# A change to a kernel

A Trainium2 kernel in raw Bass. Each change is traced through the code before it is run; then its result is given, and at the end why.

## The inputs

The reference program's inputs, by name, type and shape:

~~~text
x: float32 [64, 128, 256]
adj: int32 [64, 128, 128]
L0_gnn_ln1_g: float32 [256]
L0_gnn_ln1_b: float32 [256]
L0_gnn_ln2_g: float32 [256]
L0_gnn_ln2_b: float32 [256]
L0_gnn_wq: float32 [256, 256]
L0_gnn_bq: float32 [256]
L0_gnn_wk: float32 [256, 256]
L0_gnn_bk: float32 [256]
L0_gnn_wv: float32 [256, 256]
L0_gnn_bv: float32 [256]
L0_gnn_wo: float32 [256, 256]
L0_gnn_bo: float32 [256]
L0_gnn_w1: float32 [256, 1024]
L0_gnn_b1: float32 [1024]
L0_gnn_w2: float32 [1024, 256]
L0_gnn_b2: float32 [256]
L1_gnn_Wq: float32 [256, 256]
L1_gnn_Wk: float32 [256, 256]
L1_gnn_Wv: float32 [256, 256]
L1_gnn_Wo: float32 [256, 256]
L1_gnn_bo: float32 [256]
L1_gnn_gamma: float32 [256]
L1_gnn_beta: float32 [256]
~~~

## The kernel

This version passes the check below. Parts that the changes do not touch are left out, as marked.

~~~python
import concourse.bass as bass
from concourse import mybir
from contextlib import ExitStack
GRAPHS, NODES, D = 64, 128, 256
HEADS = 8
HD = D // HEADS
HIDDEN = 4 * D
PER = 4
GROUPS = GRAPHS // PER + 1
TOK = PER * NODES
KT = D // 128
HT = HIDDEN // 128
HPT = 128 // HD
WARM = 10
EPS = 1e-5
# ... lines 16 to 19 left out
ALL = slice(None)
def size(g):
    return 2 if isinstance(g, int) and g in (0, GROUPS - 1) else PER
def pairs(g):
    return range(size(g) // 2)
def graph0(g):
    return 0 if isinstance(g, int) and g == 0 else PER * g - 2
def pair0(g):
    return 0 if isinstance(g, int) and g == 0 else 2 * g - 1
def ln0(g):
    return 0 if isinstance(g, int) and g == 0 else 13 * g - 6
def ln_end(g):
    return ln0(g) + 3 * size(g) + 1
def is_last(g):
    return isinstance(g, int) and g == GROUPS - 1
def toks(g):
    return slice(0, NODES * size(g))
def of_pair(q):
    return slice(2 * q, 2 * q + 2)
def build(nc, x, adj, ln1_g, ln1_b, ln2_g, ln2_b, wq, bq, wk, bk, wv, bv, wo, bo, w1, b1, w2, b2,
# ... lines 40 to 42 left out
    def group_of(t, inner, g):
        if isinstance(g, int) and g == 0:
            return t[0:2].rearrange(f"b {inner} -> n b {inner[-1]}")
        if isinstance(g, int) and g == GROUPS - 1:
            return t[GRAPHS - 2:GRAPHS].rearrange(f"b {inner} -> n b {inner[-1]}")
        return t[2:GRAPHS - 2].rearrange(f"(g b) {inner} -> g n b {inner[-1]}", b=PER)[g - 1]
    with ExitStack() as ctx:
        def sb(name, shape, dt=f32):
            return ctx.enter_context(nc.sbuf_tensor(name, shape, dt))
        def sem(name):
            return ctx.enter_context(nc.semaphore(name))
# ... lines 54 to 58 left out
        w2_p = parts("w2", [128, HT, D])
# ... lines 60 to 71 left out
        minus_half = sb("minus_half", [128, PER])
# ... lines 73 to 94 left out
        x1_b2 = sb("x1_b2", [128, PER, D])
        n2T = parts("n2T", [128, KT, TOK])
        hT = parts("hT", [128, HT, TOK])
        x2 = sb("x2", [128, PER, D])
        x2T_f = sb("x2T_f", [128, KT, TOK])
        x2T = parts("x2T", [128, KT, TOK])
        tT = sb("tT", [128, KT, TOK])
        vo = sb("vo", [128, PER, D])
        p1 = sb("p1", [128, PER, NODES])
        p1T = sb("p1T", [128, PER, NODES])
# ... lines 105 to 111 left out
        def home(n, g):
            return (own if is_last(g) else usual)[n]
# ... lines 114 to 117 left out
        raw = {"wk": x1[:, 0:KT, :], "wq": x1[:, KT:2 * KT, :], "wv": square(pen1[:, :, :]),
               "wq1": x2[:, 0:KT, :], "wk1": x2[:, KT:2 * KT, :],
               "wv1": square(p1[:, :, :]), "wo1": square(p1T[:, :, :])}
        raw["wo"] = kT[:, :, 2 * NODES:]
        w1_raw = (flat(x2T_f[:, :, :]), flat(tT[:, :, :]))
        w2_raw = (y[:, :, :], vo[:, :, :])
        l1_T = {"wq1": x1_b2[:, 0:KT, :], "wk1": x1_b2[:, KT:2 * KT, :], "wv1": x2[:, 0:KT, :]}
        bv_cols = x1[:, KT, :].rearrange("p (t n) -> p t n", t=KT)
        lns = {n: dict(stats=sb(f"stats{n}", [128, PER, 6]), mv=sb(f"mv{n}", [128, PER, 2]),
                       ve=sb(f"ve{n}", [128, PER]), rstd=sb(f"rstd{n}", [128, PER])) for n in (1, 2, 3, 4)}
        def ln_of(n, g):
            return lns[4 if n == 3 and is_last(g) else n]
        bank = [ctx.enter_context(nc.psum_tensor(f"bank{i}", [128, 512], f32)) for i in range(8)]
        av_bank, wo_bank = 0, 1
        up_bank = (4, 5, 6, 7)
        down_bank = (4, 5)
        nx_bank, k_bank, q_bank, v_bank = (6, 7), (5, 6), (5, 4), (6, 5)
        x2_bank, t_bank, s1_bank, vo_bank = (7, 4), (7, 4), 5, (6, 7)
# ... lines 136 to 147 stand in the diff
        adj_load = sem("adj_load")
        out_store = sem("out_store")
        dve_half, pool_ident = sem("dve_half"), sem("pool_ident")
        pe_cols, dve_cols = sem("pe_cols"), sem("dve_cols")
        act_hi, dve_lo = sem("act_hi"), sem("dve_lo")
# ... lines 153 to 155 left out
        stand_dve, stand_pool = sem("stand_dve"), sem("stand_pool")
# ... lines 157 to 160 left out
        pe_up, pe_down = sem("pe_up"), sem("pe_down")
        pe_x2T = sem("pe_x2T")
        pe_t, pe_vo = sem("pe_t"), sem("pe_vo")
        pe_s1, pe_p1T, pe_av1 = sem("pe_s1"), sem("pe_p1T"), sem("pe_av1")
# ... lines 165 to 170 left out
        act_x2T, act_x2T_hi = sem("act_x2T"), sem("act_x2T_hi")
        act_t, act_vo = sem("act_t"), sem("act_vo")
        act_p1, act_p1T = sem("act_p1"), sem("act_p1T")
        ln_dve = {n: sem(f"ln{n}_dve") for n in (1, 2, 3)}
# ... lines 175 to 177 left out
        dve_n2T = sem("dve_n2T")
        dve_h = sem("dve_h")
        dve_x2 = sem("dve_x2")
        dve_x2T = sem("dve_x2T")
        dve_t, dve_vo = sem("dve_t"), sem("dve_vo")
# ... lines 183 to 188 stand in the diff
        pool_pen1, pool_adj_f = sem("pool_pen1"), sem("pool_adj_f")
        pool_xbo, pool_x1b, pool_x2b = sem("pool_xbo"), sem("pool_x1b"), sem("pool_x2b")
        pool_out = sem("pool_out")
# ... lines 192 to 197 stand in the diff
            def load_x(g):
                if not (isinstance(g, int) and g <= 1):
                    sp.wait_ge(ln_dve[1], ln0(g))
                    sp.wait_ge(pool_xbo, g)
                sp.dma_start(xs[:, 0:size(g), :], group_of(x, "n d", g)).then_inc(x_load, 16)
            def load_adj(g):
                sp.wait_ge(pool_bias, g)
                sp.dma_start(adj_i[:, 0:size(g), :], group_of(adj, "n k", g)).then_inc(adj_load, 16)
            def load_weight(n, dst, src):
                sp.dma_start(dst, src.rearrange("(t p) n -> p t n", p=128)).then_inc(w_load[n], 16)
            def store(g):
                sp.wait_ge(pool_out, 2 * g + 2)
                sp.dma_start(group_of(out, "n d", g), y[:, 0:size(g), :]).then_inc(out_store, 16)
            def load_row(dst, src, signal):
                sp.dma_start(dst[:, :], src.rearrange("(a d) -> a d", a=1).to_broadcast([128, D])).then_inc(signal, 16)
            sp.dma_start(x_bo[:, 0:2, :], group_of(x, "n d", 0)).then_inc(x0_load, 16)
            load_weight("wk", raw["wk"], wk)
            for n, src, k in vectors[4:]:
                sp.dma_start(vec_rows[first_col[n]:first_col[n] + k, :], src.rearrange("(t p) -> t p", p=128)).then_inc(vec_load, 16)
# ... lines 217 to 222 left out
            for t in range(KT):
                sp.dma_start(w1_raw[t], w1[128 * t:128 * t + 128]).then_inc(w_load["w1"], 16)
            for n, src in (("wq1", wq1), ("wk1", wk1), ("wv1", wv1), ("wo1", wo1)):
                sp.dma_start(raw[n], src.rearrange("(t p) n -> p t n", p=128)).then_inc(w_load["l1"], 16)
# ... lines 227 to 235 left out
            with sp.Fori(4, GROUPS - 1) as g:
                load_adj(g)
                load_x(g)
                store(g - 3)
            load_adj(GROUPS - 1)
# ... lines 241 to 252 stand in the diff
            def mm3(out, a, b, first=True, last=True):
                (a_hi, a_lo), (b_hi, b_lo) = a, b
                mm(out, a_hi, b_hi, start=first, stop=False)
                mm(out, a_hi, b_lo, start=False, stop=False)
                return mm(out, a_lo, b_hi, start=False, stop=last)
            def both(p, *index):
                return [part[index] for part in p]
            def nodes(b):
                return slice(128 * b, 128 * b + 128)
            def row(b):
                return slice(D * (b % 2), D * (b % 2) + D)
# ... lines 264 to 267 left out
            def shift_columns(dst, w, b, cols_out):
                for m in range(cols_out):
                    for t in range(KT):
                        last = mm(dst[:, m:m + 1], w(t, m), b[:, t:t + 1], start=(t == 0), stop=(t == KT - 1))
# ... lines 272 to 289 left out
            def shifts_up():
                pe.wait_ge(w_load["w1"], 32)
                shift_columns(bank[7], lambda t, m: w1_raw[t][:, nodes(m)], cols["ln2_b"], HT).then_inc(pe_shift, 1)
# ... lines 293 to 303 left out
            def l1_product(k):
# ... lines 305 to 307 left out
                else:
                    pe.wait_ge(act_l1, 2)
                    pe.wait_ge(dve_h, 6)
# ... lines 311 to 316 left out
            def norm_transpose(g):
# ... lines 318 to 320 left out
                pe.wait_ge(ln_dve[1], ln_end(g))
# ... lines 322 to 325 left out
            def project_k(g, m):
# ... lines 327 to 332 left out
                if m == 1 and not (isinstance(g, int) and g <= 1):
                    pe.wait_ge(act_v, pair0(g) + 1)
# ... lines 335 to 355 left out
            def scores(g, q):
# ... lines 357 to 359 left out
                pe.wait_ge(dve_x1, pair0(g) + q)
# ... lines 361 to 369 left out
            def p_transpose(g, q):
                for r in range(HPT):
                    pe.wait_ge(dve_p, 4 * (pair0(g) + q) + r + 1)
# ... lines 373 to 375 left out
            def attend(g, q):
                pe.wait_ge(act_pT, 2 * (pair0(g) + q) + 2)
                pe.wait_ge(dve_pT, 2 * (pair0(g) + q) + 2)
                pe.wait_ge(act_v, pair0(g) + q + 1)
# ... lines 380 to 385 left out
            def out_project(g, q):
                if isinstance(g, int) and g == 0:
                    pe.wait_ge(dve_wo, 1)
                pe.wait_ge(dve_attn, pair0(g) + q + 1)
# ... lines 390 to 394 left out
            def n2_transpose(g, P, B):
# ... lines 396 to 399 left out
                pe.wait_ge(ln_dve[2], ln_end(g))
# ... lines 401 to 404 left out
            def mlp_up(g, j, A):
                if j == 0:
                    pe.wait_ge(dve_n2T, 2 * g + 2)
                if is_last(g):
                    if j >= 4:
                        pe.wait_ge(dve_h, HT * g + j - 3)
                elif j == 0:
                    pe.wait_ge(act_p1T, g)
                elif j == 1 and A:
                    pe.wait_ge(act_v, pair0(g + 1) + size(g + 1) // 2)
                elif j == 2:
                    pe.wait_ge(dve_y, graph0(g) - 2 if not isinstance(g, int) or g > 1 else graph0(g))
                elif j == 3:
                    pe.wait_ge(dve_y, graph0(g))
                elif j >= 4:
                    pe.wait_ge(dve_h, HT * g + j - 3)
                for t in range(KT):
                    last = mm3(bank[at("up", g)[j % 4]][:, toks(g)], both(w1_p, ALL, t, nodes(j)), both(n2T, ALL, t, toks(g)),
                               t == 0, t == KT - 1)
                last.then_inc(pe_up, 1)
            def mlp_down(g, q):
                if q == 0:
                    pe.wait_ge(dve_h, HT * g + 5)
                for b in (2 * q, 2 * q + 1):
                    for j in range(HT):
                        if b == 0:
                            pe.wait_ge(dve_h, HT * g + j + 1)
# ... lines 432 to 439 stand in the diff
                    last.then_inc(pe_x2T, 1)
            def t_project(g):
                pe.wait_ge(dve_x2T, 2 * g + 2)
                for m in range(KT):
                    for t in range(KT):
                        last = mm3(bank[at("t", g)[m]][:, toks(g)], both(qk1_p, ALL, t, nodes(m)),
                                   both(home("x2T", g), ALL, t, toks(g)),
                                   t == 0, t == KT - 1)
                    last.then_inc(pe_t, 1)
            def scores1(g, P):
# ... lines 450 to 453 left out
                for b in range(size(g)):
                    for t in range(KT):
                        last = mm(bank[at("s1", g)][:, nodes(b)], home("tT", g)[:, t, nodes(b)], home("x2T_f", g)[:, t, nodes(b)],
                                  start=(t == 0), stop=(t == KT - 1))
                last.then_inc(pe_s1, 1)
            def vo_project(g, q, A):
                if isinstance(g, int) and g == 0:
                    pe.wait_ge(dve_lo, SPLIT["vo1"])
                if A:
                    pe.wait_ge(dve_n2T, 2 * g + 3 + q)
                for b in (2 * q, 2 * q + 1):
                    for t in range(KT):
                        last = mm3(bank[at("vo", g)[q]][:, row(b)], both(home("x2T", g), ALL, t, nodes(b)), both(vo1_p, ALL, t),
                                   t == 0, t == KT - 1)
                last.then_inc(pe_vo, 1)
            def p1_transpose(g):
                pe.wait_ge(act_p1, graph0(g) + size(g))
# ... lines 471 to 485 stand in the diff
                first = isinstance(gb, int) and gb == 0
                if first:
                    pe.wait_ge(dve_lo, SPLIT["w1"])
                for j in range(4):
                    if first and j == 3:
                        pe.wait_ge(dve_lo, SPLIT["qk1"])
                    mlp_up(gb, j, A)
                if A:
                    p_transpose(ga, 0)
                if B:
                    mlp_up(gb, 4, A)
                if A:
                    attend(ga, 0)
                if B:
                    mlp_up(gb, 5, A)
                if B:
                    mlp_up(gb, 6, A)
                if A:
# ... lines 504 to 533 left out
                    project_q(gp, 0)
                    project_q(gp, 1, B)
                if A:
                    n2_transpose(ga, P, B)
                if B:
# ... lines 539 to 544 stand in the diff
                    p1_transpose(gb)
                if P and size(gp) > 2:
                    if B:
# ... lines 548 to 554 stand in the diff
                p_transpose(ga, 0)
                mlp_up(gb, 4, True)
                attend(ga, 0)
                mlp_up(gb, 5, True)
                mlp_up(gb, 6, True)
                out_project(ga, 0)
                mlp_up(gb, 7, True)
                mlp_down(gb, 0)
                n2_transpose(ga, False, False)
                mlp_down(gb, 1)
                for j in range(4):
                    mlp_up(ga, j, False)
                x2_transpose(gb)
# ... lines 568 to 585 stand in the diff
            warm(3)
            norm_transpose(0)
            shifts_kq()
            pe.wait_ge(dve_nxT, 2)
            pe.wait_ge(dve_lo, SPLIT["wk"])
# ... lines 591 to 624 left out
        def _(act):
# ... lines 626 to 628 left out
            def identity(dst, src, **kw):
                return run(dst, src, ACT.Identity, **kw)
# ... lines 631 to 653 left out
            def nxT_copy(g):
                for t in range(KT):
                    act.wait_ge(pe_nxT, 2 * g + t + 1)
                    identity(nxT[0][:, t, toks(g)], bank[nx_bank[t]][:, toks(g)]).then_inc(act_nxT, 1)
            def k_copy(g, t):
                act.wait_ge(pe_k, 2 * g + t + 1)
                if t == 0:
                    act.wait_ge(pe_s, pair0(g))
                run(kT[:, t, toks(g)], bank[k_bank[t]][:, toks(g)], ACT.Identity, bias=cols["bk"][:, t:t + 1]).then_inc(act_k, 1)
            def q_copy(g, t):
                act.wait_ge(pe_q, 2 * g + t + 1)
                run(qT[:, t, toks(g)], bank[q_bank[t]][:, toks(g)], ACT.Identity, bias=cols["bq"][:, t:t + 1]).then_inc(act_q, 1)
            def v_copy(g, q):
                act.wait_ge(pe_v, pair0(g) + q + 1)
                act.wait_ge(pe_av, pair0(g) - 1 if q == 0 and not (isinstance(g, int) and g < 2) else pair0(g))
                identity(v[:, of_pair(q), :, :],
                         bank[v_bank[q]][:, :].rearrange("p (b h d) -> p b h d", b=2, h=HEADS)).then_inc(act_v, 1)
            def exps(g, q, r):
                act.wait_ge(dve_s, 4 * (pair0(g) + q) + r + 1)
                for place in range(4):
                    last = run(bank[r][:, NODES * place:NODES * place + NODES], p_s[:, r, place, :], ACT.Exp, scale=-1.0,
                               bias=neg_max[:, r, place:place + 1], accum_out=psum[:, r, place:place + 1])
                last.then_inc(act_p, 1)
            def pT_copy(g, q, r):
                act.wait_ge(pe_pT, 4 * (pair0(g) + q) + r + 1)
# ... lines 679 to 682 left out
            def attn_high(g, q):
                act.wait_ge(pe_av, pair0(g) + q + 1)
                act.wait_ge(pe_wo, pair0(g) + q)
                identity(avT[0][:, :, :], bank[av_bank][:, :].rearrange("p (h n) -> p h n", h=4)).then_inc(act_attn, 1)
            def n2T_copy(g):
                for t in range(KT):
                    act.wait_ge(pe_n2T, 2 * g + t + 1)
                    identity(n2T[0][:, t, toks(g)], bank[at("n2", g)[t]][:, toks(g)]).then_inc(act_n2T, 1)
            def gelu(g, j):
                act.wait_ge(pe_up, HT * g + j + 1)
                h = bank[at("up", g)[j % 4]][:, toks(g)]
                run(h, h, ACT.Gelu, bias=cols["b1"][:, j:j + 1]).then_inc(act_h, 1)
                act.wait_ge(act_h, HT * g + j + 1)
                act.wait_ge(pe_down, pair0(g))
                identity(hT[0][:, j, toks(g)], h).then_inc(act_h_hi, 1)
            def x2T_copy(g):
                for t in range(KT):
                    act.wait_ge(pe_x2T, 2 * g + t + 1)
                    identity(home("x2T_f", g)[:, t, toks(g)], bank[at("x2", g)[t]][:, toks(g)]).then_inc(act_x2T, 1)
            def x2T_high(g):
# ... lines 703 to 708 stand in the diff
            def exps1(g):
                act.wait_ge(dve_s1, g + 1)
                act.wait_ge(dve_r1, g)
                for b in range(size(g)):
                    p = home("p1", g)[:, b, :]
                    run(p, p, ACT.Exp, scale=-1.0, bias=neg_max1[:, b:b + 1],
                        accum_out=sum1[:, b:b + 1]).then_inc(act_p1, 1)
            def vo_copy(g, q=0):
                act.wait_ge(pe_vo, pair0(g) + q + 1)
                run(home("vo", g)[:, of_pair(q), :], bank[at("vo", g)[q]][:, :].rearrange("p (b d) -> p b d", b=2), ACT.Identity).then_inc(act_vo, 1)
            def p1T_copy(g):
                act.wait_ge(pe_p1T, g + 1)
                run(home("p1T", g)[:, 0:size(g), :], bank[at("p1", g)][:, toks(g)].rearrange("p (b n) -> p b n", b=size(g)),
                    ACT.Identity).then_inc(act_p1T, 1)
            def turn(gp, ga, gb):
                P, A, B = gp is not None, ga is not None, gb is not None
                A2 = A and size(ga) > 2
# ... lines 726 to 755 left out
                if B:
                    x2T_copy(gb)
                    x2T_high(gb)
# ... lines 759 to 762 left out
                    t_copy(gb)
                if P:
                    q_copy(gp, 0)
                    q_copy(gp, 1)
                if A:
# ... lines 768 to 778 stand in the diff
                        v_copy(gp, 1)
                    exps(gp, 0, 2)
                    exps(gp, 0, 3)
            def last_turn(ga, gb):
                run(probe[:, :], minus_half[:, 0:1], ACT.Gelu)
# ... lines 784 to 790 left out
                for j in range(5, HT):
# ... lines 792 to 795 left out
                x2T_copy(gb)
                x2T_high(gb)
                for j in range(4, HT):
                    gelu(ga, j)
                t_copy(gb)
# ... lines 801 to 808 stand in the diff
                vo_copy(ga)
                p1T_copy(ga)
            act.wait_ge(dve_half, 1)
            run(probe[:, :], minus_half[:, 0:1], ACT.Exp)
# ... lines 813 to 824 left out
            exps(0, 0, 0)
# ... lines 826 to 855 left out
        def _(dve):
            V = nc.vector
            V.memset(minus_half[:, :], -0.5).then_inc(dve_half, 1)
# ... lines 859 to 863 left out
            def shifts_kq():
                dve.wait_ge(pe_shift, 1)
                V.tensor_tensor(cols["bk"], bank[2][:, 0:KT], cols["bk"], ALU.add).then_inc(dve_shift, 1)
                V.tensor_tensor(cols["bq"], bank[2][:, KT:2 * KT], cols["bq"], ALU.add).then_inc(dve_shift, 1)
                dve.wait_ge(dve_shift, 3)
                V.tensor_scalar(cols["bq"], cols["bq"], SCALE0, None, ALU.mult).then_inc(dve_shift, 1)
            def shift_v():
                dve.wait_ge(pe_shift, 2)
                V.tensor_tensor(cols["bv"], bank[5][:, 0:KT], cols["bv"], ALU.add).then_inc(dve_shift, 1)
                dve.wait_ge(dve_shift, 5)
                dve.wait_ge(dve_lo, SPLIT["wq"])
                V.tensor_copy(bv_cols, cols["bv"][:, :, None].to_broadcast([128, KT, 128])).then_inc(dve_shift, 1)
            def shift_bo():
                dve.wait_ge(pe_shift, 3)
                dve.wait_ge(bo_load, 16)
                V.tensor_tensor(rows["bo"][:, :], bank[4][:, 0:D], rows["bo"][:, :], ALU.add).then_inc(dve_shift, 1)
            def shifts_up():
                dve.wait_ge(pe_shift, 4)
                V.tensor_tensor(cols["b1"], bank[7][:, 0:HT], cols["b1"], ALU.add).then_inc(dve_shift, 1)
# ... lines 883 to 897 left out
            def l1_copy(i, n):
                dve.wait_ge(pe_l1, 1 + i)
                V.tensor_copy(l1_T[n], bank[l1_bank[i]][:, :].rearrange("p (c d) -> p c d", c=KT)).then_inc(dve_l1, 1)
# ... lines 901 to 904 left out
            def sums(n, g, src, graphs):
                for b in graphs:
                    V.bn_stats(ln_of(n, g)["stats"][:, b, :], src[:, b, :]).then_inc(ln_dve[n], 1)
            def moments(n, g):
                t, s, k = ln_of(n, g), ln_dve[n], size(g)
                dve.wait_ge(s, ln0(g) + k)
                dve.sem_inc(stand_dve, 1)
                for b in range(k):
                    V.bn_aggr(t["mv"][:, b, :], t["stats"][:, b, :]).then_inc(s, 1)
                dve.wait_ge(s, ln0(g) + 2 * k)
                dve.wait_ge(ln_pool[n], g)
                V.tensor_scalar(t["ve"][:, 0:k], t["mv"][:, 0:k, 1], EPS, None, ALU.add).then_inc(s, 1)
            def normed(n, g, src, dst):
                t, s = ln_of(n, g), ln_dve[n]
                dve.wait_ge(ln_pool[n], g + 1)
                dve.sem_inc(stand_dve, 1)
                for b in range(size(g)):
                    V.tensor_scalar(dst[:, b, :], src[:, b, :], t["mv"][:, b, 0:1], t["rstd"][:, b:b + 1],
                                    ALU.subtract, ALU.mult).then_inc(s, 1)
# ... lines 924 to 935 left out
            def nxT_low(g):
                for t in range(KT):
                    dve.wait_ge(act_nxT, 2 * g + t + 1)
                    low(nxT[1][:, t, toks(g)], bank[nx_bank[t]][:, toks(g)], nxT[0][:, t, toks(g)]).then_inc(dve_nxT, 1)
            def biased(g, q, r):
                dve.wait_ge(pe_s, pair0(g) + q + 1)
                if q == 0 and r == 0:
                    dve.wait_ge(pool_bias, g + 1)
                dve.sem_inc(stand_dve, 1)
# ... lines 945 to 949 left out
            def divided(g, q, r):
                count = 4 * (pair0(g) + q) + r + 1
                dve.wait_ge(act_p, count)
                V.reciprocal(rsum[:, r, :], psum[:, r, :]).then_inc(dve_r, 1)
                dve.wait_ge(dve_r, count)
                V.tensor_tensor(p_s[:, r, :, :], bank[r][:, :].rearrange("p (h n) -> p h n", h=4),
                                rsum[:, r, :, None].to_broadcast([128, 4, NODES]), ALU.mult).then_inc(dve_p, 1)
            def pT_copy(g, q, r):
                dve.wait_ge(pe_pT, 4 * (pair0(g) + q) + r + 1)
                V.tensor_copy(pT[:, r, :, :], bank[r][:, :].rearrange("p (h n) -> p h n", h=4)).then_inc(dve_pT, 1)
# ... lines 960 to 962 left out
            def attn_low(g, q):
                dve.wait_ge(act_attn, pair0(g) + q + 1)
                low(avT[1][:, :, :], bank[av_bank][:, :].rearrange("p (h n) -> p h n", h=4),
                    avT[0][:, :, :]).then_inc(dve_attn, 1)
            def residual1(g, q, B):
                dve.wait_ge(pe_wo, pair0(g) + q + 1)
                if q == 0:
                    dve.wait_ge(pool_xbo, g + 1)
                    if B:
                        dve.wait_ge(pool_x1b, g)
                V.tensor_tensor(x1[:, of_pair(q), :], bank[wo_bank][:, :].rearrange("p (b d) -> p b d", b=2),
                                x_bo[:, of_pair(q), :], ALU.add).then_inc(dve_x1, 1)
            def sums2(g, q):
                dve.wait_ge(dve_x1, pair0(g) + q + 1)
                dve.sem_inc(stand_dve, 1)
# ... lines 978 to 980 left out
            def n2T_low(g):
                for t in range(KT):
                    dve.wait_ge(act_n2T, 2 * g + t + 1)
                    low(n2T[1][:, t, toks(g)], bank[at("n2", g)[t]][:, toks(g)], n2T[0][:, t, toks(g)]).then_inc(dve_n2T, 1)
# ... lines 985 to 996 stand in the diff
                for t in range(KT):
                    dve.wait_ge(act_x2T_hi, 2 * g + t + 1)
                    x_p = home("x2T", g)
                    low(x_p[1][:, t, toks(g)], bank[at("x2", g)[t]][:, toks(g)], x_p[0][:, t, toks(g)]).then_inc(dve_x2T, 1)
            def t_copy(g):
                dve.wait_ge(pe_t, 2 * g + 2)
                V.tensor_copy(home("tT", g)[:, 1, toks(g)], bank[at("t", g)[1]][:, toks(g)]).then_inc(dve_t, 1)
            def biased1(g):
                dve.wait_ge(pe_s1, g + 1)
                dve.wait_ge(pool_pen1, g + 1)
                dve.sem_inc(stand_dve, 1)
                for b in range(size(g)):
                    last = V.tensor_tensor_reduce(home("p1", g)[:, b, :], bank[at("s1", g)][:, NODES * b:NODES * b + NODES],
                                                  pen1[:, b, :], -1.0, -3.0 * MASKED, ALU.add, ALU.min, neg_max1[:, b:b + 1])
                last.then_inc(dve_s1, 1)
            def vo_copy(g, q=1):
                dve.wait_ge(pe_vo, pair0(g) + q + 1)
                V.tensor_copy(vo[:, of_pair(q), :], bank[at("vo", g)[q]][:, :].rearrange("p (b d) -> p b d", b=2)).then_inc(dve_vo, 1)
            def inverse_sums1(g):
                dve.wait_ge(act_p1, graph0(g) + size(g))
                V.reciprocal(rsum1[:, 0:size(g)], sum1[:, 0:size(g)]).then_inc(dve_r1, 1)
            def residual3(g, q):
                if q == 0:
                    dve.wait_ge(dve_r1, g + 1)
# ... lines 1021 to 1029 stand in the diff
                dve.wait_ge(dve_y, graph0(g) + size(g))
                dve.sem_inc(stand_dve, 1)
# ... lines 1032 to 1049 stand in the diff
                P, A, B, C = gp is not None, ga is not None, gb is not None, gc is not None
                A2 = A and size(ga) > 2
                if C:
                    sums3(gc)
                if B:
                    h_low(gb, 0)
                if A:
                    pT_copy(ga, 0, 1)
                    pT_copy(ga, 0, 3)
                if C:
                    moments(3, gc)
# ... lines 1061 to 1066 left out
                if A:
# ... lines 1068 to 1142 left out
            def last_turn(ga, gb, gc):
# ... lines 1144 to 1156 left out
                moments(2, ga)
# ... lines 1158 to 1161 left out
                residual2(gb, 0)
                n2T_low(ga)
                residual2(gb, 1)
                for j in range(4):
                    h_low(ga, j)
                x2T_low(gb)
# ... lines 1168 to 1192 stand in the diff
            V.tensor_copy(vec_cols[:, :], bank[4][:, 0:COLS]).then_inc(dve_cols, 1)
            dve.wait_ge(dve_cols, 1)
            V.tensor_scalar(ln1_gs[:, :], cols["ln1_g"], SCALE0, None, ALU.mult).then_inc(dve_shift, 1)
            norm1(0)
            low_weight("wk", wk_p, cols["ln1_g"])
# ... lines 1198 to 1202 left out
            moments(1, 1)
# ... lines 1204 to 1238 left out
            with dve.Fori(3, GROUPS - 2) as g:
                turn(g + 1, g, g - 1, g - 2)
            turn(GROUPS - 1, GROUPS - 2, GROUPS - 3, GROUPS - 4)
            last_turn(GROUPS - 1, GROUPS - 2, GROUPS - 3)
        @block.gpsimd
        def _(pool):
            P = nc.gpsimd
# ... lines 1246 to 1248 left out
                            pattern=[[-1, 128]], channel_multiplier=1).then_inc(pool_ident, 1)
            def row_of(n, k):
                return rows[n][:, None, :].to_broadcast([128, k, D])
            def rstd(n, g):
                k = size(g)
# ... lines 1254 to 1259 stand in the diff
                pool.wait_ge(pool_adj_f, g)
                pool.sem_inc(stand_pool, 1)
                P.tensor_copy(adj_g[:, 0:k, :], adj_i[:, 0:k, :]).then_inc(pool_adj, 1)
                pool.wait_ge(pool_adj, g + 1)
                pool.sem_inc(stand_pool, 1)
                P.tensor_scalar(pen0[:, 0:k, :], adj_g[:, 0:k, :], 0.0, MASKED, ALU.is_le, ALU.mult).then_inc(pool_pen0, 1)
            def edges(g):
# ... lines 1267 to 1269 left out
                pool.sem_inc(stand_pool, 1)
                P.tensor_scalar(adj_s[:, 0:k, :], adj_g[:, 0:k, :], 0.1, None, ALU.mult).then_inc(pool_edge, 1)
                pool.wait_ge(pool_edge, 2 * g + 1)
                P.tensor_tensor(adj_s[:, 0:k, :], adj_s[:, 0:k, :], adj_g[:, 0:k, :], ALU.mult).then_inc(pool_edge, 1)
            def bias(g):
                k = size(g)
                pool.wait_ge(dve_s, 4 * pair0(g))
                pool.wait_ge(pool_pen0, g + 1)
                pool.wait_ge(pool_edge, 2 * g + 2)
                P.tensor_tensor(bias0[:, 0:k, :], adj_s[:, 0:k, :], pen0[:, 0:k, :], ALU.add).then_inc(pool_bias, 1)
            def mask1(g):
# ... lines 1281 to 1283 left out
                pool.sem_inc(stand_pool, 1)
                P.tensor_scalar(pen1[:, 0:k, :], adj_f[:, 0:k, :], 0.0, MASKED, ALU.is_equal, ALU.mult).then_inc(pool_pen1, 1)
            def move_up(g):
# ... lines 1287 to 1289 left out
                pool.sem_inc(stand_pool, 1)
                P.tensor_copy(adj_f[:, 0:k, :], adj_g[:, 0:k, :]).then_inc(pool_adj_f, 1)
            def first_x_plus_bo():
                pool.wait_ge(ln_dve[1], ln_end(0))
                pool.wait_ge(dve_shift, 7)
                P.tensor_tensor(x_bo[:, 0:2, :], x_bo[:, 0:2, :], row_of("bo", 2), ALU.add).then_inc(pool_xbo, 1)
            def x_plus_bo(g):
                k = size(g)
                pool.wait_ge(x_load, 16 * g)
                pool.wait_ge(dve_x1, pair0(g))
                P.tensor_tensor(x_bo[:, 0:k, :], xs[:, 0:k, :], row_of("bo", k), ALU.add).then_inc(pool_xbo, 1)
            def x1_plus_b2(g):
                k = size(g)
                pool.wait_ge(dve_x1, pair0(g) + k // 2)
# ... lines 1304 to 1306 left out
                else:
                    pool.wait_ge(dve_x2, pair0(g))
                P.tensor_tensor(x1_b2[:, 0:k, :], x1[:, 0:k, :], row_of("b2", k), ALU.add).then_inc(pool_x1b, 1)
            def x2_plus_bo(g):
                k = size(g)
                pool.wait_ge(pe_x2T, 2 * g + 2)
                x = home("x2", g)
                P.tensor_tensor(x[:, 0:k, :], x[:, 0:k, :], row_of("bo1", k), ALU.add).then_inc(pool_x2b, 1)
            def gain(g, graphs):
                pool.wait_ge(ln_dve[3], ln_end(g) - size(g) + graphs)
                o = home("y", g)
                P.tensor_tensor(o[:, 0:graphs, :], o[:, 0:graphs, :], row_of("gamma", graphs), ALU.mult).then_inc(pool_out, 1)
            def offset(g, graphs):
                pool.wait_ge(pool_out, 2 * g + 1)
                o = home("y", g)
                P.tensor_tensor(o[:, 0:graphs, :], o[:, 0:graphs, :], row_of("beta", graphs), ALU.add).then_inc(pool_out, 1)
            def turn(gp, ga, gb, gc):
                P, A, B, C = gp is not None, ga is not None, gb is not None, gc is not None
                if C:
                    rstd(3, gc)
                if P:
                    rstd(1, gp)
                    pool.wait_ge(ln_dve[1], ln_end(gp))
# ... lines 1330 to 1338 left out
                if A and B:
                    rstd(2, ga)
                    pool.wait_ge(ln_dve[2], ln_end(ga))
                if P:
                    x_plus_bo(gp)
                if A:
# ... lines 1345 to 1348 left out
            def last_turn(ga, gb, gc):
                rstd(3, gc)
                pool.wait_ge(ln_dve[3], ln_end(gc))
                gain(gc, size(gc))
                offset(gc, size(gc))
                rstd(2, ga)
                pool.wait_ge(ln_dve[2], ln_end(ga))
                x1_plus_b2(ga)
# ... lines 1357 to 1364 stand in the diff
            bias(0)
            move_up(0)
            rstd(1, 1)
            pool.wait_ge(ln_dve[1], ln_end(1))
# ... lines 1369 to 1372 left out
            rstd(2, 0)
            pool.wait_ge(ln_dve[2], ln_end(0))
# ... lines 1375 to 1380 left out
            with pool.Fori(3, GROUPS - 2) as g:
# ... lines 1382 to 1403 left out
~~~

## The check

Each version is built for the chip and then run in the instruction-level simulator with its race detector on. The run must end, and the outputs must be finite and agree with the reference within bounds. A version can fail by a data race, a semaphore race, a deadlock, NaN or inf, wrong values, a read of memory that it has not written, or a refusal by the build. The simulator fills memory that was never written with NaN and refuses most reads of bytes that still belong to an earlier tile.

## Change 1, to the kernel above

~~~diff
--- before.py
+++ after.py
@@ -136,12 +136,16 @@
         p1_bank, av1_bank, n2_bank = 4, (6, 7), (6, 7)
         usual_banks = dict(up=up_bank, down=down_bank, n2=n2_bank, x2=x2_bank, t=t_bank, s1=s1_bank, vo=vo_bank,
                            p1=p1_bank, av1=av1_bank)
-        own_banks = dict(up=(0, 1, 2, 3), down=(0,), n2=(2, 3), x2=(2, 3), t=(2, 3), s1=1, vo=(0,), p1=3, av1=(2,))
+        own_banks = dict(up=(0, 1, 2, 3), down=(0, 1), n2=(2, 3), x2=(2, 3), t=(4, 5), s1=1, vo=(0,), p1=3, av1=(2, 1))
         l1_bank, l1_mm_bank = (5, 4, 5), (7, 5)
         def at(n, g):
             if n == "n2" and isinstance(g, int) and g == 0:
                 return own_banks["n2"]
             return (own_banks if is_last(g) else usual_banks)[n]
+        def av1_place(g, b):
+            if is_last(g):
+                return bank[at("av1", g)[b]][:, 0:D]
+            return bank[at("av1", g)[b // 2]][:, D * (b % 2):D * (b % 2) + D]
         w_load = {n: sem(f"{n}_load") for n in ("wk", "wq", "wv", "wo", "w1", "w2", "l1")}
         vec_load, row_load, bo_load = sem("vec_load"), sem("row_load"), sem("bo_load")
         x0_load, x_load = sem("x0_load"), sem("x_load")
@@ -183,6 +187,7 @@
         dve_s1, dve_r1 = sem("dve_s1"), sem("dve_r1")
         dve_y = sem("dve_y")
         dve_out = sem("dve_out")
+        end_dve, end_pool = sem("end_dve"), sem("end_pool")
         ln_pool = {n: sem(f"ln{n}_pool") for n in (1, 2, 3)}
         pool_adj, pool_pen0, pool_edge = sem("pool_adj"), sem("pool_pen0"), sem("pool_edge")
         pool_bias = sem("pool_bias")
@@ -192,6 +197,7 @@
         row_loads = [(rows["b2"], b2), (rows["bo1"], bo1), (rows["gamma"], gamma),
                      (rows["beta"], beta)]
         VECS_ALL, ROWS_ALL, L1_ALL = 16 * len(vectors), 16 * len(row_loads), 16 * 4
+        END = ((GROUPS - 2, 0), (GROUPS - 2, 1), (GROUPS - 1, 0))
         block = ctx.enter_context(nc.Block())
         @block.sync
         def _(sp):
@@ -241,12 +247,14 @@
             load_x(GROUPS - 1)
             for g in range(GROUPS - 4, GROUPS - 2):
                 store(g)
-            sp.wait_ge(dve_out, PER)
-            sp.dma_start(group_of(out, "n d", GROUPS - 2), y[:, :, :]).then_inc(out_store, 16)
+            for q in range(2):
+                sp.wait_ge(dve_out, 2 * q + 2)
+                sp.dma_start(out[graph0(GROUPS - 2) + 2 * q:graph0(GROUPS - 2) + 2 * q + 2].rearrange("b n d -> n b d"),
+                             y[:, of_pair(q), :]).then_inc(out_store, 16)
             for b in range(2):
                 sp.wait_ge(dve_out, PER + b + 1)
                 sp.dma_start(out[GRAPHS - 2 + b], home("y", GROUPS - 1)[:, b, :]).then_inc(out_store, 16)
-            sp.wait_ge(out_store, 16 * (GROUPS + 1))
+            sp.wait_ge(out_store, 16 * (GROUPS + 2))
         @block.tensor
         def _(pe):
             mm, tr = nc.tensor.matmul, nc.tensor.transpose
@@ -432,8 +440,18 @@
                         last = mm3(bank[at("down", g)[q]][:, row(b)], both(hT, ALL, j, nodes(b)), both(w2_p, ALL, j),
                                    j == 0, j == HT - 1)
                 last.then_inc(pe_down, 1)
+            def last_down(g, b, tiles):
+                if b == 0 and tiles[0] == 0:
+                    pe.wait_ge(dve_h, HT * g + 5)
+                for j in tiles:
+                    if b == 0:
+                        pe.wait_ge(dve_h, HT * g + j + 1)
+                    last = mm3(bank[at("down", g)[b]][:, row(0)], both(hT, ALL, j, nodes(b)), both(w2_p, ALL, j),
+                               j == 0, j == HT - 1)
+                if tiles[-1] == HT - 1:
+                    last.then_inc(pe_down, 1)
             def x2_transpose(g):
-                pe.wait_ge(dve_x2, pair0(g) + size(g) // 2)
+                pe.wait_ge(dve_x2, pair0(g) + (size(g) if is_last(g) else size(g) // 2))
                 for t in range(KT):
                     for b in range(size(g)):
                         last = tr(bank[at("x2", g)[t]][:, nodes(b)], home("x2", g)[:, b, 128 * t:128 * t + 128], ident[:, :])
@@ -471,15 +489,21 @@
                 for b in range(size(g)):
                     last = tr(bank[at("p1", g)][:, nodes(b)], home("p1", g)[:, b, :], ident[:, :])
                 last.then_inc(pe_p1T, 1)
-            def attend1(g):
-                pe.wait_ge(act_p1T, g + 1)
+            def attend1(g, q):
+                if q == 0:
+                    pe.wait_ge(act_p1T, g + 1)
+                for b in (2 * q, 2 * q + 1):
+                    last = mm(av1_place(g, b), home("p1T", g)[:, b, :], home("vo", g)[:, b, :], start=True, stop=True)
+                    if is_last(g):
+                        last.then_inc(pe_av1, 1)
+                if not is_last(g):
+                    last.then_inc(pe_av1, 1)
+            def attend1_pairs(g):
                 pe.wait_ge(act_vo, g + 1)
                 if size(g) > 2:
                     pe.wait_ge(dve_vo, g)
                 for q in pairs(g):
-                    for b in (2 * q, 2 * q + 1):
-                        last = mm(bank[at("av1", g)[q]][:, row(b)], home("p1T", g)[:, b, :], home("vo", g)[:, b, :], start=True, stop=True)
-                    last.then_inc(pe_av1, 1)
+                    attend1(g, q)
             def turn(gp, ga, gb):
                 P, A, B = gp is not None, ga is not None, gb is not None
                 A2 = A and size(ga) > 2
@@ -539,6 +563,15 @@
                     scores1(gb, P)
                 if P:
                     scores(gp, 0)
+                if is_last(gp):
+                    vo_project(gb, 0, A)
+                    p1_transpose(gb)
+                    vo_project(gb, 1, A)
+                    pe.wait_ge(act_vo, gb + 1)
+                    attend1(gb, 0)
+                    pe.wait_ge(dve_vo, gb)
+                    attend1(gb, 1)
+                    return
                 if B:
                     for q in pairs(gb):
                         vo_project(gb, q, A)
@@ -548,7 +581,7 @@
                         pe.wait_ge(dve_s1, gb + 1)
                     project_v(gp, 1)
                 if B:
-                    attend1(gb)
+                    attend1_pairs(gb)
             def last_turn(ga, gb):
                 for j in range(4):
                     mlp_up(gb, j, True)
@@ -568,18 +601,24 @@
                 for j in range(4, HT):
                     mlp_up(ga, j, False)
                 t_project(gb)
+                vo_project(gb, 0, False)
                 scores1(gb, False)
-                vo_project(gb, 0, False)
-                mlp_down(ga, 0)
+                last_down(ga, 0, range(0, HT))
+                last_down(ga, 1, range(0, 2))
                 p1_transpose(gb)
+                last_down(ga, 1, range(2, HT))
+                pe.wait_ge(dve_vo, gb)
+                attend1(gb, 0)
                 x2_transpose(ga)
                 vo_project(gb, 1, False)
                 t_project(ga)
-                attend1(gb)
+                pe.wait_ge(act_vo, gb + 1)
+                attend1(gb, 1)
                 scores1(ga, False)
                 vo_project(ga, 0, False)
                 p1_transpose(ga)
-                attend1(ga)
+                pe.wait_ge(act_vo, ga + 1)
+                attend1(ga, 0)
             pe.wait_ge(pool_ident, 2)
             warm(WARM)
             vector_columns()
@@ -703,6 +742,13 @@
                 for t in range(KT):
                     act.wait_ge(act_x2T, 2 * g + t + 1)
                     identity(home("x2T", g)[0][:, t, toks(g)], home("x2T_f", g)[:, t, toks(g)]).then_inc(act_x2T_hi, 1)
+            def last_x2T(g):
+                for t in range(KT):
+                    act.wait_ge(pe_x2T, 2 * g + t + 1)
+                    identity(home("x2T", g)[0][:, t, toks(g)], bank[at("x2", g)[t]][:, toks(g)]).then_inc(act_x2T_hi, 1)
+                for t in range(KT):
+                    act.wait_ge(dve_x2T, 2 * g + t + 1)
+                    identity(home("x2T_f", g)[:, t, toks(g)], bank[at("x2", g)[t]][:, toks(g)]).then_inc(act_x2T, 1)
             def t_copy(g):
                 act.wait_ge(pe_t, 2 * g + 1)
                 run(home("tT", g)[:, 0, toks(g)], bank[at("t", g)[0]][:, toks(g)], ACT.Identity).then_inc(act_t, 1)
@@ -768,11 +814,13 @@
                     n2T_copy(ga)
                 if B:
                     exps1(gb)
-                if P:
+                if P and not is_last(gp):
                     exps(gp, 0, 0)
                 if B:
                     vo_copy(gb)
                     p1T_copy(gb)
+                if is_last(gp):
+                    exps(gp, 0, 0)
                 if P:
                     exps(gp, 0, 1)
                     if size(gp) > 2:
@@ -801,8 +849,7 @@
                 run(probe[:, :], minus_half[:, 0:1], ACT.Exp)
                 exps1(gb)
                 p1T_copy(gb)
-                x2T_copy(ga)
-                x2T_high(ga)
+                last_x2T(ga)
                 vo_copy(gb, 1)
                 t_copy(ga)
                 exps1(ga)
@@ -985,12 +1032,16 @@
             def h_low(g, j):
                 dve.wait_ge(act_h_hi, HT * g + j + 1)
                 low(hT[1][:, j, toks(g)], bank[at("up", g)[j % 4]][:, toks(g)], hT[0][:, j, toks(g)]).then_inc(dve_h, 1)
+            def last_residual2(g, b):
+                dve.wait_ge(pe_down, pair0(g) + b + 1)
+                if b == 0:
+                    dve.wait_ge(pool_x1b, g + 1)
+                V.tensor_tensor(home("x2", g)[:, b, :], bank[at("down", g)[b]][:, 0:D], x1_b2[:, b, :], ALU.add).then_inc(dve_x2, 1)
             def residual2(g, q):
                 dve.wait_ge(pe_down, pair0(g) + q + 1)
                 if q == 0:
                     dve.wait_ge(pool_x1b, g + 1)
-                    if not is_last(g):
-                        dve.wait_ge(dve_y, graph0(g))
+                    dve.wait_ge(dve_y, graph0(g))
                 V.tensor_tensor(home("x2", g)[:, of_pair(q), :], bank[at("down", g)[q]][:, :].rearrange("p (b d) -> p b d", b=2),
                                 x1_b2[:, of_pair(q), :], ALU.add).then_inc(dve_x2, 1)
             def x2T_low(g):
@@ -1021,9 +1072,12 @@
                     dve.wait_ge(pool_x2b, g + 1)
                     if not is_last(g):
                         dve.wait_ge(out_store, 16 * g)
-                dve.wait_ge(pe_av1, pair0(g) + q + 1)
+                if not is_last(g):
+                    dve.wait_ge(pe_av1, pair0(g) + q + 1)
                 for b in (2 * q, 2 * q + 1):
-                    V.scalar_tensor_tensor(out=home("y", g)[:, b, :], in0=bank[at("av1", g)[q]][:, D * (b % 2):D * (b % 2) + D],
+                    if is_last(g):
+                        dve.wait_ge(pe_av1, pair0(g) + b + 1)
+                    V.scalar_tensor_tensor(out=home("y", g)[:, b, :], in0=av1_place(g, b),
                                            scalar=rsum1[:, b:b + 1], in1=home("x2", g)[:, b, :],
                                            op0=ALU.mult, op1=ALU.add).then_inc(dve_y, 1)
             def sums3(g):
@@ -1032,18 +1086,35 @@
                 sums(3, g, home("y", g), range(size(g)))
             def norm3(g):
                 normed(3, g, home("y", g), home("y", g))
-            def gained3(g):
+            def end_sums(u):
+                g, q = END[u]
+                dve.wait_ge(dve_y, graph0(g) + 2 * q + 2)
+                dve.sem_inc(stand_dve, 1)
+                for b in (2 * q, 2 * q + 1):
+                    V.bn_stats(ln_of(3, g)["stats"][:, b, :], home("y", g)[:, b, :]).then_inc(end_dve, 1)
+            def end_moments(u):
+                g, q = END[u]
+                t = ln_of(3, g)
+                dve.wait_ge(end_dve, 7 * u + 2)
+                dve.wait_ge(ln_pool[3], GROUPS - 2)
+                dve.sem_inc(stand_dve, 1)
+                for b in (2 * q, 2 * q + 1):
+                    V.bn_aggr(t["mv"][:, b, :], t["stats"][:, b, :]).then_inc(end_dve, 1)
+                dve.wait_ge(end_dve, 7 * u + 4)
+                V.tensor_scalar(t["ve"][:, of_pair(q)], t["mv"][:, of_pair(q), 1], EPS, None, ALU.add).then_inc(end_dve, 1)
+            def end_gained(u):
+                g, q = END[u]
                 o, t = home("y", g), ln_of(3, g)
-                dve.wait_ge(ln_dve[3], ln0(g) + 2 * size(g))
                 dve.wait_ge(row_load, ROWS_ALL)
-                for b in range(size(g)):
+                for b in (2 * q, 2 * q + 1):
                     V.scalar_tensor_tensor(out=o[:, b, :], in0=o[:, b, :], scalar=t["mv"][:, b, 0:1], in1=rows["gamma"][:, :],
-                                           op0=ALU.subtract, op1=ALU.mult).then_inc(ln_dve[3], 1)
-            def shifted3(g):
+                                           op0=ALU.subtract, op1=ALU.mult).then_inc(end_dve, 1)
+            def end_shifted(u):
+                g, q = END[u]
                 o, t = home("y", g), ln_of(3, g)
-                dve.wait_ge(ln_pool[3], g + 1)
-                dve.wait_ge(ln_dve[3], ln_end(g))
-                for b in range(size(g)):
+                dve.wait_ge(end_pool, u + 1)
+                dve.wait_ge(end_dve, 7 * u + 7)
+                for b in (2 * q, 2 * q + 1):
                     V.scalar_tensor_tensor(out=o[:, b, :], in0=o[:, b, :], scalar=t["rstd"][:, b:b + 1], in1=rows["beta"][:, :],
                                            op0=ALU.mult, op1=ALU.add).then_inc(dve_out, 1)
             def turn(gp, ga, gb, gc):
@@ -1168,25 +1239,30 @@
                 for j in range(4, HT):
                     h_low(ga, j)
                 t_copy(gb)
+                vo_copy(gb, 0)
                 biased1(gb)
-                vo_copy(gb, 0)
                 inverse_sums1(gb)
-                residual2(ga, 0)
+                last_residual2(ga, 0)
+                last_residual2(ga, 1)
+                residual3(gb, 0)
                 x2T_low(ga)
+                end_sums(0)
+                end_moments(0)
+                end_gained(0)
                 t_copy(ga)
-                for q in pairs(gb):
-                    residual3(gb, q)
+                residual3(gb, 1)
+                end_shifted(0)
                 biased1(ga)
-                sums3(gb)
+                end_sums(1)
+                end_moments(1)
                 inverse_sums1(ga)
-                moments(3, gb)
-                gained3(gb)
+                end_gained(1)
+                end_shifted(1)
                 residual3(ga, 0)
-                sums3(ga)
-                moments(3, ga)
-                gained3(ga)
-                shifted3(gb)
-                shifted3(ga)
+                end_sums(2)
+                end_moments(2)
+                end_gained(2)
+                end_shifted(2)
             sums1(0)
             moments(1, 0)
             dve.wait_ge(pe_cols, 1)
@@ -1254,6 +1330,11 @@
                 pool.wait_ge(ln_dve[n], ln0(g) + 2 * k + 1)
                 t = ln_of(n, g)
                 P.tensor_tensor(t["rstd"][:, 0:k], t["ve"][:, 0:k], minus_half[:, 0:k], ALU.pow).then_inc(ln_pool[n], 1)
+            def end_rstd(u):
+                g, q = END[u]
+                t = ln_of(3, g)
+                pool.wait_ge(end_dve, 7 * u + 5)
+                P.tensor_tensor(t["rstd"][:, of_pair(q)], t["ve"][:, of_pair(q)], minus_half[:, of_pair(q)], ALU.pow).then_inc(end_pool, 1)
             def adjacency(g):
                 k = size(g)
                 pool.wait_ge(adj_load, 16 * g + 16)
@@ -1357,8 +1438,8 @@
                 x2_plus_bo(gb)
                 mask1(ga)
                 x2_plus_bo(ga)
-                rstd(3, gb)
-                rstd(3, ga)
+                for u in range(len(END)):
+                    end_rstd(u)
             rstd(1, 0)
             adjacency(0)
             edges(0)
~~~

### Trace

1. Hunks in order.
   - `own_banks`: down (0,1), t (4,5), av1 (2,1); `av1_place` added.
   - New semaphores `end_dve`, `end_pool`; table `END`.
   - SP: the store of group 15 splits in two; final count is GROUPS+2.
   - PE: `last_down`, a new `dve_x2` count, `attend1(g,q)`, a branch of `turn` for last `gp`, and a new tail order.
   - ACT: `last_x2T`; `exps(gp,0,0)` moves behind `p1T_copy` when `gp` is last.
   - DVE: `last_residual2`, `residual3` per graph, `end_*` in place of `gained3`/`shifted3`, new tail order.
   - Pool: `end_rstd` in place of two `rstd(3,..)`.

2. Constants: GROUPS = 17, last `ga` = 16 (size 2), `gb` = 15, `gc` = 14. `graph0(15)`=58, `graph0(16)`=62, `pair0(15)`=29, `pair0(16)`=31.

3. Do the stores count right? Groups 0..14 give 15, group 15 gives 2, group 16 gives 2: 19 × 16 = 304 = 16*(17+2). `residual3(15,0)` waits `out_store` 240; the next store is issued only after `dve_out` 2, which follows it, so only stores 0..14 can meet that wait. Slices are out[58:60] and out[60:62] from y[:,0:2] and y[:,2:4]. While the first is being read, DVE writes only y[:,2:4]. Closed.

4. `last_down`. Bank 0 starts after `dve_h` 133, the low part of j=4, its last reader. Tile b=0 waits up to 136, so bank 1 (j=5, count 134) is free for b=1. The b=1 chain is split at j=2 with `p1_transpose(15)` between; that goes to bank 4. The Trainium skill (PSUM) says a starting matmul clears bits only over its own bank's zero region, so bank 1's sum survives. `pe_down` goes 31 → 32 → 33; `last_residual2` waits 32 and 33. `dve_x2` goes 31 → 33, and `x2_transpose(16)` waits 31+2 = 33. Each output is 256 fp32, half a bank.

5. Banks along the PE tail.
   - vo(15,0) in bank 6: last readers were `h_low(15,6)` and older; mlp_down and the x2 waits cover them.
   - s1(15) in 5: `residual2(15,1)` read it before `dve_x2`.
   - p1(15) in 4: t[1] there is read by DVE `t_copy(15)`, ahead of `biased1(15)` on DVE and so ahead of `act_p1` 62.
   - av1(15,0) in 6: its reader `vo_copy(15,0)` on DVE gives `dve_vo` 15, waited.
   - x2(16) in 2,3: up readers done at `dve_h` 136.
   - vo(15,1) in 7: t[0] read by ACT before exps1(15), hence before `act_p1`.
   - t(16) in 4,5: p1T copy of 15 closed by `act_p1T` 16; s1(15) closed through `dve_s1` into exps1.
   - av1(15,1) in 7: `act_vo` 16.
   - s1(16) in 1: `dve_x2` 33.
   - vo(16) in 0: the same 33.
   - p1(16) in 3: x2[1] readers precede ACT `t_copy(16)`, exps1(16), `act_p1` 64.
   - av1(16) in 2 and 1: s1(16) was read before exps1(16), `act_p1` 64.

   `residual3(16)` may read bank 2 while bank 1 is written; the banks differ.

6. `last_x2T`: can ACT and DVE meet in one bank? ACT high t=0 reads bank 2, then t=1 reads bank 3 while DVE low t=0 reads bank 2. DVE low t=1 waits `act_x2T_hi` 34. The fp32 copies wait `dve_x2T` 33 and 34, so each bank has one reader at a time. The fp32 copy now lands after `dve_x2T`, so `t_project`'s wait no longer covers `x2T_f` for `scores1(16)`. ACT runs `t_copy(16)` after it; scores1 needs tT[:,0], whose producer signals `act_t`. The exact wait in scores1 is left out, but the skill's strict FIFO statement for ScalarE makes that signal follow the copies.

7. vo and av1 counts. ACT `vo_copy`: groups 0..14 give 15, `vo_copy(15,1)` 16, `vo_copy(16)` 17. DVE: groups 1..14 give 14, `vo_copy(15,0)` 15. Waits are 15, 16, 17. `pe_av1`: 29 → 30 → 31, then 32 and 33 per graph; residual3 waits 30, 31, 32, 33.

8. `end_*` counts. Unit 0: stats 2, aggr 4, ve 5, gained 7. Unit 1: 9, 11, 12, 14. Unit 2: 16, 18, 19, 21. Waits 7u+2, 7u+4, 7u+5, 7u+7 agree. `dve_y` is 60, 62, 64 where asked. `ln_pool[3]` ≥ 15 is met by groups 0..14. gained writes y after stats have finished (count 2) and reads mv after 7u+4; shifted waits `end_pool` u+1. The u=0 and u=1 slices of mv/ve/rstd are disjoint, and u=2 uses tile set 4.

9. Shared small tiles. `rsum1`: `inverse_sums1(16)` writes columns 0:2, which `residual3(15,0)` read; DVE's own wait for `dve_y` 60 in `end_sums(0)` comes between them. `sum1`: exps1(16) waits `dve_r1` 16. `neg_max1`: `biased1(16)` follows `inverse_sums1(15)`, which waited for exps1(15). All close.

10. Cycle among engines in the tail? DVE blocks in `last_residual2(16,1)` on PE, which needs `act_p1` 62, from exps1(15), from `biased1(15)`, earlier on DVE. `residual3(15,0)` needs `p1T_copy(15)`, free to run. `x2T_low(16)` needs ACT high, which needs `x2_transpose(16)`. `end_shifted(0)` needs Pool to pass mask1(16) and x2_plus_bo(16) (`pe_x2T` 34); neither needs later DVE work. `residual3(15,1)` needs `vo_copy(15,1)`, behind `dve_x2T` 34, already given. No cycle.

11. Branch for gp=16, gb=14 in `turn`. `size(gp)` is 2, so the removed `project_v(gp,1)` would not run. p1 in bank 4 before vo1 touches no bank 7; attend q0 waits `act_vo` 15 (bank 6), q1 waits `dve_vo` 14 (bank 7). exps(16,0,0) now sits behind vo_copy and p1T_copy, which need `dve_n2T` 31 through vo_project. Were DVE's `divided(16,0,0)` placed ahead of `n2T_low(15)`, this would hang; those lines are left out. PE issues `n2_transpose` before scores1 and scores, so the printed order shows no such cycle.

12. Weighing: every printed count and bank closes. The riskiest new access is the delayed `x2T_f` copy read by `scores1(16)`, closed by ACT's order into `t_copy(16)`. What remains is the unseen DVE order of step 11 and the aliases of the own buffers. The forecast is a pass.

Verdict before the run: it passes the check (chance of passing: 84 in 100).

### Result

The version passed the check. It also gave the right result on a Trainium2 chip.

## Why change 1 passed

A near version failed with a data race:

~~~text
PsumBankConflict: PSUM bank conflict (core 0): DVE READ(bank2) and the earlier PE WRITE(bank2) both use PSUM bank 2, partitions 0-31, and nothing orders them: the earlier instruction is PE instruction #6356 and engine DVE is only synchronized with PE instructions through #6355.
Prior Instruction I-2690 :  PE Matmult out=[dt.float32@bank2_set+256:[[512, 128], [1, 256]]] in=[dt.float32@x_bo_set+256:[[1024, 128], [1, 256]], dt.float32@bias0_set+128:[[512, 128], [1, 128]]] start_tensor_calc=True stop_tensor_calc=True tile_size=(128, 128) tile_position=(0, 0)  update:S[pe_av1]++1
[cut]
~~~

From that version to this one:

~~~diff
--- before.py
+++ after.py
@@ -137,5 +137,5 @@
         usual_banks = dict(up=up_bank, down=down_bank, n2=n2_bank, x2=x2_bank, t=t_bank, s1=s1_bank, vo=vo_bank,
                            p1=p1_bank, av1=av1_bank)
-        own_banks = dict(up=(0, 1, 2, 3), down=(0, 1), n2=(2, 3), x2=(2, 3), t=(4, 5), s1=1, vo=(0,), p1=3, av1=(2,))
+        own_banks = dict(up=(0, 1, 2, 3), down=(0, 1), n2=(2, 3), x2=(2, 3), t=(4, 5), s1=1, vo=(0,), p1=3, av1=(2, 1))
         l1_bank, l1_mm_bank = (5, 4, 5), (7, 5)
         def at(n, g):
@@ -143,4 +143,8 @@
                 return own_banks["n2"]
             return (own_banks if is_last(g) else usual_banks)[n]
+        def av1_place(g, b):
+            if is_last(g):
+                return bank[at("av1", g)[b]][:, 0:D]
+            return bank[at("av1", g)[b // 2]][:, D * (b % 2):D * (b % 2) + D]
         w_load = {n: sem(f"{n}_load") for n in ("wk", "wq", "wv", "wo", "w1", "w2", "l1")}
         vec_load, row_load, bo_load = sem("vec_load"), sem("row_load"), sem("bo_load")
@@ -490,5 +494,5 @@
                     pe.wait_ge(act_p1T, g + 1)
                 for b in (2 * q, 2 * q + 1):
-                    last = mm(bank[at("av1", g)[q]][:, row(b)], home("p1T", g)[:, b, :], home("vo", g)[:, b, :], start=True, stop=True)
+                    last = mm(av1_place(g, b), home("p1T", g)[:, b, :], home("vo", g)[:, b, :], start=True, stop=True)
                     if is_last(g):
                         last.then_inc(pe_av1, 1)
@@ -1074,5 +1078,5 @@
                     if is_last(g):
                         dve.wait_ge(pe_av1, pair0(g) + b + 1)
-                    V.scalar_tensor_tensor(out=home("y", g)[:, b, :], in0=bank[at("av1", g)[q]][:, D * (b % 2):D * (b % 2) + D],
+                    V.scalar_tensor_tensor(out=home("y", g)[:, b, :], in0=av1_place(g, b),
                                            scalar=rsum1[:, b:b + 1], in1=home("x2", g)[:, b, :],
                                            op0=ALU.mult, op1=ALU.add).then_inc(dve_y, 1)
~~~

The easiest place to break is the last group's attention product. `attend1(g, q)` signals after each matmul when `is_last(g)`, and `residual3` waits per graph: `dve.wait_ge(pe_av1, pair0(g) + b + 1)`, which is 32 and then 33 for group 16. After 32, DVE may read graph 0 while PE still writes graph 1. `own_banks` has `av1=(2, 1)`, and `av1_place` returns `bank[at("av1", g)[b]][:, 0:D]`, so the read uses bank 2 and the running write uses bank 1.

The near version had `av1=(2,)` and told the two graphs apart only by columns. Its message names the PE write at `bank2_set+256`, the second graph's half, as #6356, with DVE synchronized only through #6355. The DVE instruction is cut off; likely it is graph 0's `scalar_tensor_tensor`. The columns are disjoint, but the message counts the bank. The Trainium skill's PSUM page says the same: two engines collide on one bank and quadrant even at different addresses.

Bank 1 is free by then. `biased1(ga)` has read the scores there before `exps1(ga)` raises `act_p1` to 64, and `p1_transpose` waits for that ahead of `attend1(ga, 0)`.

The trace in hindsight. The forecast was right. Step 5 decided it: "residual3(16) may read bank 2 while bank 1 is written; the banks differ", with `act_p1` 64 closing the earlier use of bank 1. Step 7's waits 32 and 33 for the last group recount correctly. 

Step 12 called the delayed `x2T_f` copy the riskiest access, while the near version's run shows the shared `av1` bank as the place that broke. Step 6 rested on the left-out waits of `scores1`. Step 11 rested on the left-out DVE order of `divided` and `n2T_low`. Step 12 also left the aliases of the own buffers open. The pass settles these doubts for the simulator's check, and the chip run separately gave the right result.

To carry over. When a wait on a group of matmuls is split into one wait per matmul, check that the operand released early and the output still being written lie in different PSUM banks or quadrants, since disjoint columns of one bank and quadrant still conflict, and check that the added bank's previous reader is done.
